# A change to a kernel

A Trainium2 kernel in raw Bass. Each change is traced through the code before it is run; then its result is given, and at the end why.

## The inputs

From the reference program:

~~~python
kernel_name = 'mk_gnn_resnorm_d1_gnn_r8_3713f8'
_drawn_inputs = setup_inputs
def setup_inputs(seed: int=0):
    np.random.seed(seed)
    _w = jnp.asarray
    def _rec_inputs():
        import jax
        import jax.numpy as jnp
        _gk = jax.random.key(seed)
        x = -0.000202 + 1 * jax.random.normal(jax.random.fold_in(_gk, 1), (6250, 128), jnp.float32)
        src = jax.random.randint(jax.random.fold_in(_gk, 2), (200000,), 0, 6250, jnp.int32)
        dst = jnp.minimum((6250 * jax.random.uniform(jax.random.fold_in(_gk, 3), (200000,)) ** 2.0).astype(jnp.int32), 49999)
        _o = jnp.argsort(dst, stable=True)
        src = src[_o]
        dst = dst[_o]
        edge_attr_64 = -7.08334e-05 + 0.999895 * jax.random.normal(jax.random.fold_in(_gk, 11), (200000, 64), jnp.float32)
        return (x, src, dst, edge_attr_64)
    x, src, dst, edge_attr_64 = _rec_inputs()
    def _L0_gnn_setup():
        import jax, jax.numpy as jnp
        import numpy as np
        N = 6250
        E = 75000
        HID = 128
        EDIM = 64
        BN_EPS = 1e-05
        key = jax.random.key(seed)
        ks = jax.random.split(key, 10)
        s = 1.0 / np.sqrt(HID)
        se = 1.0 / np.sqrt(EDIM)
        return {'x': jax.random.normal(ks[0], (N, HID), jnp.float32), 'edge_attr': jax.random.normal(ks[1], (E, EDIM), jnp.float32), 'We': jax.random.uniform(ks[2], (EDIM, HID), jnp.float32, -se, se), 'be': jnp.zeros((HID,), jnp.float32), 'W1': jax.random.uniform(ks[3], (HID, HID), jnp.float32, -s, s), 'b1': jnp.zeros((HID,), jnp.float32), 'W2': jax.random.uniform(ks[4], (HID, HID), jnp.float32, -s, s), 'b2': jnp.zeros((HID,), jnp.float32), 'gamma': jnp.ones((HID,), jnp.float32), 'beta': jnp.zeros((HID,), jnp.float32), 'eps': jnp.zeros((), jnp.float32), 'edge_index': jax.random.randint(ks[5], (2, E), 0, N, jnp.int32)}
    _L0_gnn_all = _L0_gnn_setup()
    _L0_gnn_in = {k: v for k, v in _L0_gnn_all.items() if k in ('We', 'be', 'W1', 'b1', 'W2', 'b2', 'gamma', 'beta', 'eps')}
    del _L0_gnn_all
    return {'x': x, 'src': src, 'dst': dst, 'edge_attr_64': edge_attr_64, 'L0_gnn_We': _L0_gnn_in['We'], 'L0_gnn_be': _L0_gnn_in['be'], 'L0_gnn_W1': _L0_gnn_in['W1'], 'L0_gnn_b1': _L0_gnn_in['b1'], 'L0_gnn_W2': _L0_gnn_in['W2'], 'L0_gnn_b2': _L0_gnn_in['b2'], 'L0_gnn_gamma': _L0_gnn_in['gamma'], 'L0_gnn_beta': _L0_gnn_in['beta'], 'L0_gnn_eps': _L0_gnn_in['eps']}
def setup_inputs(seed=0):
    import zlib
    import numpy as np
    out = dict(_drawn_inputs(seed))
    spreads = {'L0_gnn_be': (0.0, 0.1),
     'L0_gnn_b1': (0.0, 2.0),
     'L0_gnn_b2': (0.0, 2.0),
     'L0_gnn_gamma': (1.0, 0.2),
     'L0_gnn_beta': (0.0, 0.1)}
    factors = {}
    for name, (base, spread) in spreads.items():
        noise = np.random.default_rng([zlib.crc32(name.encode()), seed]).standard_normal(out[name].shape)
        drawn = base * np.exp(spread * noise) if base else spread * noise
        out[name] = jnp.asarray(drawn.astype(out[name].dtype))
    for name, factor in factors.items():
        out[name] = (out[name] * factor).astype(out[name].dtype)
    return out
~~~

## The kernel

This version passes the check below. Parts that the changes do not touch are left out, as marked.

~~~python
import concourse.bass as bass
from concourse import mybir
from contextlib import ExitStack
def gine_layer_kernel(
    nc: bass.Bass,
    x: bass.AP,
    xt: bass.AP,
    src_loop: bass.AP,
    src_row: bass.AP,
    src_col: bass.AP,
    dst_tiles: bass.AP,
    dst_last: bass.AP,
# ... lines 13 to 23 left out
):
# ... lines 25 to 31 left out
    P = 128
    N, HID = x.shape
    EDIM, E = eat.shape
# ... lines 35 to 37 left out
    WIN = 64
# ... lines 39 to 43 left out
    RING = ROUND // 2
# ... lines 45 to 54 left out
    assert 0 <= LASTT < GROUP and REST > 0 and src_loop.shape[0] == ITERS * SPANS and STEPS % TURN == 0
    NBLK = -(-N // P)
    SUB = 112
    NSUB = 2 * -(-N // (2 * SUB))
    BANKW = 512
    GBLK = -(-GROUPS // P)
    PIECE = -(-NSUB // 4)
    PIECES = [(b, min(PIECE, NSUB - b)) for b in range(0, NSUB, PIECE)]
# ... lines 63 to 68 left out
    NPAIR = NSUB // 2
# ... lines 70 to 79 left out
    UNBIASED = 10
    CLOSE = 11
    BANKS = (3, 7, 4)
    assert NPAIR == NTILE * PAIRS and CAP * PAIRS == P
    VISIT = [[] for _ in range(VISITS)]
    for k in range(NB):
        t = 0
        for d, count in enumerate(SHARE[k]):
            VISIT[(FIRST[k] + d) % VISITS] += [(-((FIRST[k] + d) // VISITS), k, t + e) for e in range(count)]
            t += count
        assert t == NTILE
    def ring_of(p):
        return (p % NSTEP) % 3 if p % NSTEP < NSTEP - 4 else (p % NSTEP - (NSTEP - 4)) % 2
    def distance(of, p, length):
        return next(d for d in range(1, length + 1) if of((p - d) % length) == of(p))
    def set_of(k):
        return k % 2
    FAR = 8192.0
    CH = 484
    EARLY = 12
    EARLY_STEPS = 3
# ... lines 101 to 109 stand in the diff
    ctx = ExitStack()
    with ctx:
        def sb(name, shape, dt=fp32):
            return ctx.enter_context(nc.sbuf_tensor(name, shape, dt))
        def sem(name):
            return ctx.enter_context(nc.semaphore(name))
        accT = sb("accT", [HID, N + WIN])
        ea = [sb(f"ea{h}", [P, SPAN * 2 * P]) for h in range(PARTS)]
        xg = sb("xg", [P, RING, GROUP, HID])
        msg = sb("msg", [P, TURN, 2 * GROUP, HID])
        hot = sb("hot", [P, TURN, 2 * GROUP, WIN])
        idxb = [sb(f"idxb{h}", [P, TILES], i32) for h in range(SPANS)]
        idx_last = sb("idx_last", [P, GROUP], i32)
        rel = sb("rel", [P, FULL + 1])
        base = sb("base", [P, GROUPS])
        basei = sb("basei", [P, GROUPS], i32)
        over = sb("over", [P, 2])
        overT = sb("overT", [1, 1])
        flag = sb("flag", [1, 2], i32)
        flagf = sb("flagf", [1, 4])
        iota_i = sb("iota_i", [P, P], i32)
        ident = sb("ident", [P, P])
        epsc = sb("epsc", [P, 3])
        ones = sb("ones", [P, P])
        wea = sb("wea", [K, HID])
        we2 = sb("we2", [2 * EDIM, HID])
        beb = sb("beb", [P, HID])
        w1s = sb("w1s", [HID, HID])
        w2s = sb("w2s", [HID, HID])
        par = sb("par", [HID, 5])
        b1s, b2s, gms, bts, eps1 = (par[:, j:j + 1] for j in range(5))
        x3 = sb("x3", [P, NSUB, 3, HID], bf16)
        x3f = x3[:, :, :, :].rearrange("p b a h -> p (b a h)").bitcast(fp32)
        xT = x3f[:, 0:N]
        node = sb("node", [P, NBLK], i32)
        tri = sb("tri", [P, P], bf16)
        onesb = sb("onesb", [P, P], bf16)
        identh = sb("identh", [P, P], f16)
        winS = sb("winS", [P, HID])
        starts = sb("starts", [P, NPAIR], bf16)
        nodeu = sb("nodeu", [P, 2])
        oh = sb("oh", [P, HALF, NPAIR], bf16)
        ohlow = sb("ohlow", [P, HALF, NPAIR], bf16)
        prod = sb("prod", [P, HALF, NPAIR])
        rank = sb("rank", [P, HALF])
        late = sb("late", [P, HALF])
        slot = sb("slot", [P, HALF], f16)
        rk = sb("rk", [P, HALF, CAP], bf16)
        slotS = sb("slotS", [P, 2, EDGES], f16)
        iota = sb("iota", [P, WIN])[:, :]
        nodes = sb("nodes", [P, NBLK])[:, :]
        lowS = sb("lowS", [NPAIR, CAP], f16)
        lowB = sb("lowB", [P, 2, NPAIR * CAP], f16)
# ... lines 163 to 175 stand in the diff
        least = hot_all[:, FULL + 1:FULL + 1 + GROUPS]
        leastT = hot_all[:, FULL + 1 + GROUPS:FULL + 1 + GROUPS + GBLK]
        diag = hot_all[:, 2048:2048 + GBLK * P].rearrange("p (b n) -> p b n", n=P)
        assert FULL + 1 + GROUPS + GBLK <= 2048
        halves = hot_all[:, :].bitcast(bf16)
        NCOL = NB * ITERS * HALF
        start_of = halves[:, 0:NCOL]
        low_of = halves[:, 512:512 + NCOL]
        near = hot_all[:, 512:512 + NCOL].rearrange("p (m c) -> p m c", c=HALF)
        part_of = hot_all[:, 512 + NCOL:512 + 2 * NCOL].rearrange("p (m c) -> p m c", c=HALF)
        TBLK = LOOPED * GROUP // P
        TREST = LOOPED * GROUP - TBLK * P
        src_all = hot_all[:, 2560:2560 + (TBLK + 1) * P].bitcast(i32).rearrange("p (b e) -> p b e", e=P)
        src_f = hot_all[:, 4224:4224 + (TBLK + 1) * P].rearrange("p (b e) -> p b e", e=P)
        TABLE0 = 4288
        table = hot_all[:, TABLE0:TABLE0 + LOOPED * GROUP].bitcast(i32)
        assert TABLE0 + LOOPED * GROUP <= N
        assert 512 + 2 * NCOL <= FULL + 1 and 2560 + (TBLK + 1) * P <= 4224 and 4224 + (TBLK + 1) * P <= N and 0 < TREST
        assert all(g % 3 == 2 for g in SORTED) and ROUND % 3 == 0
        SEL1 = NPAIR * 2 * CAP
        SEL2 = NTILE * EDGES
        spare = iota_all[:, :].bitcast(bf16)
# ... lines 198 to 200 left out
        assert 4096 + SEL1 + SEL2 <= 2 * TABLE0 and 4800 + SEL1 + SEL2 <= 2 * NSUB * HID and 4 * BANK + NTILE * 3 * HID <= 4800
        rows3 = iota_all[:, 2 * BANK:2 * BANK + NTILE * 3 * HID // 2].bitcast(bf16)\
# ... lines 203 to 205 left out
        g_xg = sb("g_xg", [P, HID])
        g_msg = sb("g_msg", [P, HID])
        g_dst = sb("g_dst", [P, 4])
        g_far = sb("g_far", [P, 2])
        ps = ctx.enter_context(nc.psum_tensor("ps", [P, 8, BANK], fp32))
        cum = ps[:, 6, 384:384 + HALF * NPAIR].rearrange("p (t b) -> p t b", t=HALF)
        low_at = ps[0:NPAIR, 6, 468:468 + CAP]
        slot_at = ps[:, 6, 0:EDGES]
        found = ps[:, 5, 0:EDGES].rearrange("p (t n) -> p t n", t=HALF)
        def ps_lin(half, j):
            return ps[:, j // 2, (2 * half + j % 2) * HID:(2 * half + j % 2 + 1) * HID]
# ... lines 217 to 220 left out
        def lin_of(q, half):
            if shared_out(q):
                return ps[:, 0:2, 2 * half * HID:2 * (half + 1) * HID]
            return ps[:, side(q, half), :].rearrange("p (b n) -> p b n", b=2)
        ps_win = ps[:, 2, 0:HID]
        ps_turned = ps[:, 2, HID:2 * HID]
        ps_end = ps[:, 3, 0:WIN]
        def ps_rows(p):
            return ps[:, BANKS[ring_of(p)], 0:3 * HID]
# ... lines 230 to 291 left out
        s_relu = [sem("s_relu"), sem("s_relu_pool")]
# ... lines 293 to 298 left out
        s_shift = sem("s_shift")
        s_y = [sem(f"s_y{n}") for n in range(len(BATCHES))]
        s_out = sem("s_out")
        xb = nc.dram_tensor("xb", [N, HID], fp32, kind="Internal").ap()
# ... lines 303 to 306 left out
        assert SPAN == 5 and PARTS == 2 and ROUND % 10 == 0
        def stores(q):
            return 16 * (1 + (q == NQ - 1 and N % SUB > 0))
# ... lines 310 to 345 left out
                return sum(within(j, ROUND - 1) for j in range(i)) + within(i, g)
            return i * within(i, ROUND - 1) + (within(0, ROUND - 1) - within(i, ROUND - 1) + within(i, g))
        def run(eng, iteration):
            for i in range(ITERS):
                iteration(i)
        def closing(i, q):
            return isinstance(i, int) and i == ITERS - 1 and q >= CLOSE
        def flags_at(i, q):
            return closing(i, q) and q == CLOSE + 2
        def flags(eng):
            eng.wait_ge(s_flag, 2)
            return (eng.value_load(flag[0:1, 0:1], min_val=0, max_val=1),
                    eng.value_load(flag[0:1, 1:2], min_val=0, max_val=1))
        def early(i, q):
            if not closing(i, q):
                return []
            return [c for c in range(EARLY) if c * EARLY_STEPS // EARLY == q - CLOSE]
        ENDS = [[h for h in range(2, SPANS + 2) if ((h - 1) * SPAN - 1) // 2 == q] for q in range(STEPS)]
        LATE = LOOPED - 2 * (STEPS - CLOSE) - 2
        def bank1(c):
            return 4 if c < EARLY else 4 + c % 2
        def bank2(c):
# ... lines 368 to 375 stand in the diff
                sp.dma_start(idxb[h][:, :], src_loop[SPANS * i + h]).then_inc(s_idx[h], 16)
            def load_ea(i, h):
                at = (SPANS * i + h) * (TILES * P)
                for c, to, e0, n in RUNS[h % PARTS]:
                    sp.dma_start(ea[h % PARTS][c * EDIM:(c + 1) * EDIM, to:to + n], eat[:, at + e0:at + e0 + n])\
                      .then_inc(s_ea[h % PARTS], 16)
            sp.dma_start(idxb[0][:, :], src_loop[0]).then_inc(s_idx[0], 16)
            sp.dma_start(dsti[:, 0:FULL], dst_tiles).then_inc(s_dst, 16)
            sp.dma_start(dsti[0:REST, FULL:FULL + 1], dst_last).then_inc(s_dst, 16)
            whole = TBLK * P * P
            sp.dma_start(src_all[:, 0:TBLK, :], src_col[0:whole, :].rearrange("(b p e) o -> p b (e o)", p=P, e=P))\
              .then_inc(s_src, 16)
            sp.dma_start(src_all[0:TREST, TBLK, :], src_col[whole:whole + TREST * P, :].rearrange("(p e) o -> p (e o)", e=P))\
              .then_inc(s_src, 16)
            for h in range(1, SPANS):
                load_idx(0, h)
            load_ea(0, 0)
            load_ea(0, 1)
            for j, r in LAST:
                e0 = LAST_E0 + j * P
                sp.dma_start(idx_last[0:r, j:j + 1], src_col[e0:e0 + r, :]).then_inc(s_last, 16)
            def keep_lifted(q):
                a, b = PIECES[q][0], sum(PIECES[q])
                whole = min(b, N // SUB)
                sp.wait_ge(s_lifted, q + 1)
                sp.dma_start(xb[a * SUB:whole * SUB, :].rearrange("(b p) h -> p b h", p=SUB), xrow[0:SUB, a:whole, :])\
                  .then_inc(s_xb[q], 16)
                if whole < b:
                    sp.dma_start(xb[whole * SUB:N, :], xrow[0:N - whole * SUB, whole, :]).then_inc(s_xb[q], 16)
            def spread_lows(j, k):
                b = batch(j, k)
                wait_apart(sp, s_low, b + 1)
                if not isinstance(b, int) or b:
                    wait_apart(sp, s_lowB, 16 * b)
                sp.dma_start(lowD.rearrange("o (b r) -> (o b) r", r=CAP), lowS[:, :]).then_inc(s_lowD, 16)
                old = prior(j, k)
                if old is not None:
                    wait_apart(sp, s_sel1, old + 1)
                wait_apart(sp, s_lowD, 16 * (b + 1))
                sp.dma_start(lowB[:, set_of(k), :], lowD.partition_broadcast(P)).then_inc(s_lowB, 16)
            def span(i, h):
                wait_apart(sp, s_lin, i * ROUND + (h - 1) * SPAN)
# ... lines 418 to 421 left out
                for g in range(ahead * SPAN, (ahead + 1) * SPAN):
                    wait_apart(sp, s_xg[g % RING], gathered(j - 1, g))
# ... lines 424 to 435 left out
                                span(i, h)
                        elif not isinstance(i, int) or i + 1 < ITERS:
                            span(i + 1, h - SPANS)
                    for j, k in phase(i, q, 3):
                        spread_lows(j, k)
            run(sp, iteration)
            sp.wait_ge(s_lin, (SPANS * ITERS - 1) * SPAN)
            sp.dma_start(ea[0][0:EDIM, 0:2 * P], eat[:, LAST_E0:LAST_E0 + 2 * P]).then_inc(s_ea[0], 16)
            sp.dma_start(ea[0][EDIM:2 * EDIM, 0:E - LAST_E0 - 2 * P], eat[:, LAST_E0 + 2 * P:E]).then_inc(s_ea[0], 16)
            sp.wait_ge(s_flag, 1)
            general = sp.value_load(flag[0:1, 0:1], min_val=0, max_val=1)
            with sp.If(general > 0):
                def tile(t, r, n):
                    wait_apart(sp, g_sum, n * len(SPLIT))
                    sp.dma_start(g_idx[0:r, :], src_col[bass.ds(t * P, r), :]).then_inc(g_load, 16)
                    sp.dma_start(g_ea[0:EDIM, 0:r], eat[:, bass.ds(t * P, r)]).then_inc(g_load, 16)
                sp.dma_start(g_idx[0:P, :], src_col[0:P, :]).then_inc(g_load, 16)
                sp.dma_start(g_ea[0:EDIM, 0:P], eat[:, 0:P]).then_inc(g_load, 16)
                with sp.Fori(1, FULL) as t:
                    tile(t, P, t)
# ... lines 456 to 468 stand in the diff
            pool.iota(iota_i[:, :], pattern=[[1, P]], base=0, channel_multiplier=0).then_inc(s_const, 1)
            pool.iota(node[:, :], pattern=[[P, NBLK]], base=0, channel_multiplier=1).then_inc(s_const, 1)
            pool.wait_ge(s_const, 3)
            pool.affine_select(out=ident[:, :], in_=ident[:, :], compare_op=ALU.not_equal, fill=1.0,
                               base=0, pattern=[[-1, P]], channel_multiplier=1).then_inc(s_const, 1)
            def gather(slot, j, rows, index, done, of):
                pool.indirect_dma_start(
                    out=xg[0:rows, slot, j, :], out_offset=None, in_=of,
                    in_offset=bass.IndirectOffsetOnAxis(ap=index, axis=0)).then_inc(done, 16)
            def iteration(i):
                for g in range(ROUND):
                    h, at = divmod(g * GROUP, TILES)
                    biased = not isinstance(i, int) or i > 0 or g >= UNBIASED
                    listed = 0 < i < ITERS - 1
                    if i == 1 and g == 0:
                        wait_apart(pool, s_table, 1)
                    if at == 0 and not listed:
                        wait_apart(pool, s_idx[h], 16 if i == 0 else 32)
                    if isinstance(i, int) and i == 0 and g == UNBIASED:
                        for q in range(NQ):
# ... lines 489 to 493 left out
                        index = table[:, t:t + 1] if listed else idxb[h][:, at + j:at + j + 1]
                        gather(g % RING, j, P, index, s_xg[g % RING], xb if biased else x)
            run(pool, iteration)
            pool.wait_ge(s_last, 16 * len(LAST))
            pool.wait_ge(s_pre, LOOPED - RING + 1)
            for j, r in LAST:
                gather(0, j, r, idx_last[0:r, j:j + 1], s_xg[0], xb)
            pool.wait_ge(s_flag, 1)
            general = pool.value_load(flag[0:1, 0:1], min_val=0, max_val=1)
            with pool.If(general > 0):
                pool.wait_ge(s_h2[0], EARLY)
                pool.iota(iota_all[:, 0:N].bitcast(i32), pattern=[[1, N]], base=0, channel_multiplier=0)\
                    .then_inc(g_const, 1)
                def tile(r, n):
                    wait_apart(pool, g_load, (n + 1) * 32)
                    pool.indirect_dma_start(
                        out=g_xg[0:r, :], out_offset=None, in_=x,
                        in_offset=bass.IndirectOffsetOnAxis(ap=g_idx[0:r, :], axis=0)).then_inc(g_gat, 16)
                with pool.Fori(0, FULL) as t:
                    tile(P, t)
                tile(REST, FULL)
# ... lines 515 to 525 stand in the diff
            act.activation(epsc[:, 1:2], epsc[:, 0:1], ACT.Sqrt)
            act.dma_start(wea[0:EDIM, :], we).then_inc(s_we, 16)
            act.dma_start(wea[EDIM:K, :], be).then_inc(s_we, 16)
            act.dma_start(eps1, eps.partition_broadcast(P)).then_inc(s_we, 16)
            for c in range(2):
                act.dma_start(we2[c * EDIM:(c + 1) * EDIM, :], we).then_inc(s_we, 16)
            act.dma_start(beb[:, :], be.partition_broadcast(P)).then_inc(s_we, 16)
            whole = N // SUB
            act.wait_ge(s_pro, 2)
            act.dma_start(xrow[0:SUB, 0:whole, :], x[0:whole * SUB, :].rearrange("(b p) h -> p b h", p=SUB))\
               .then_inc(s_xrow, 16)
            act.dma_start(xrow[0:N - whole * SUB, whole, :], x[whole * SUB:N, :]).then_inc(s_xrow, 16)
            act.dma_start(accT[:, 0:N], xt).then_inc(s_xt, 16)
            for j, v in enumerate((b1, b2, gamma, beta)):
                act.dma_start(par[:, j:j + 1], v).then_inc(s_small, 16)
            act.dma_start(w1s[:, :], w1).then_inc(s_small, 16)
            act.dma_start(w2s[:, :], w2).then_inc(s_small, 16)
            def hidden(c, z):
                act.wait_ge(s_m1[z], c + 1)
                if c >= 2:
                    act.wait_ge(s_m2[z], c - 1)
                w = CHUNKS[c][1]
                act.activation(h1[:, c % 2, 0:w], ps[:, bank1(c), 0:w], ACT.Relu, bias=b1s).then_inc(s_h1[z], 1)
            def second(c, z):
                act.wait_ge(s_m2[z], c + 1)
                c0, w = CHUNKS[c]
                act.activation(h2[:, c0:c0 + w], ps[:, bank2(c), 0:w], ACT.Identity, bias=b2s)\
                   .then_inc(s_h2[z], 1)
            def part(q, which):
# ... lines 555 to 559 left out
                act.activation(x3[0:SUB, a:b, which, :], xrow[0:SUB, a:b, :], ACT.Copy).then_inc(s_part[which], 1)
# ... lines 561 to 585 left out
            def clip(n, q, half):
                act.wait_ge(s_pre, n + 1)
                to = msg[:, q % TURN, half * GROUP:(half + 1) * GROUP, :]
                act.activation(to, to, ACT.Relu).then_inc(s_msg, 1)
            held = []
            def iteration(i):
                head = isinstance(i, int) and i == 0
                for q in range(STEPS):
                    pair, n = i * STEPS + q, i * ROUND + 2 * q
                    if closing(i, q) and q == CLOSE:
                        act.wait_ge(s_st1, at_step(ITERS - 1, K1, NTILE - 1) + 1)
                        act.dma_start(xT, xt).then_inc(s_xt, 16)
# ... lines 598 to 607 left out
                    for c in early(i, q):
# ... lines 609 to 611 left out
                        if c:
                            second(c - 1, 0)
                    if closing(i, q) and q == CLOSE + EARLY_STEPS:
                        second(EARLY - 1, 0)
# ... lines 616 to 621 left out
            for q in range(-PRELUDE, 0):
# ... lines 623 to 625 left out
                if q == 2 - PRELUDE:
# ... lines 627 to 630 left out
                    act.activation(accT[:, 0:N], accT[:, 0:N], ACT.Copy, scale=eps_plus1).then_inc(s_init, 1)
# ... lines 632 to 639 left out
                for j, k, t in visit(0, 2 * q + 1):
                    keep_rows(j, k, t)
            run(act, iteration)
            general, redo = held
            keep_sums(LOOPED // 2 - 1)
            act.wait_ge(s_pre, LASTG + 1)
            k = LASTG // 2 % TURN
            act.activation(msg[:, k, 0:LASTT, :], msg[:, k, 0:LASTT, :], ACT.Relu).then_inc(s_msg, 1)
            act.activation(msg[0:REST, k, LASTT, :], msg[0:REST, k, LASTT, :], ACT.Relu).then_inc(s_msg, 1)
            with act.If(redo > 0):
                act.wait_ge(s_st, EARLY)
                for c in range(EARLY):
                    hidden(c, 1)
                    second(c, 1)
            for c in range(EARLY, len(CHUNKS)):
                hidden(c, 0)
                if c > EARLY:
                    second(c - 1, 0)
            second(len(CHUNKS) - 1, 0)
            act.wait_ge(s_bn, 1)
            act.activation(bn_sd, bn_var, ACT.Sqrt, bias=epsc[:, 0:1]).then_inc(s_sd, 1)
# ... lines 661 to 668 stand in the diff
                act.wait_ge(s_var, n + 1)
                act.activation(ln[:, DEV, b0:b0 + nb], ln[:, VAR, b0:b0 + nb], ACT.Sqrt, bias=epsc[:, 2:3],
                               scale=1.0 / HID).then_inc(s_lsd, 1)
            normed(0)
            normed(1)
            deviation(0)
            normed(2)
            for n, (b0, nb) in enumerate(BATCHES):
                if n + 3 < BY_ACT:
                    normed(n + 3)
                if n + 1 < len(BATCHES):
# ... lines 680 to 688 stand in the diff
            done = [0]
            def step(ins):
                done[0] += 1
                ins.then_inc(s_pro, 1)
                dve.wait_ge(s_pro, done[0])
            dve.memset(epsc[:, 2:3], EPS / 4)
            step(dve.memset(epsc[:, 0:1], EPS))
            step(dve.memset(xrow[:, NSUB - 1, :], 0.0))
            dve.wait_ge(s_we, 16 * 6)
# ... lines 698 to 704 stand in the diff
            dve.tensor_copy(rel[0:REST, FULL:FULL + 1], dsti[0:REST, FULL:FULL + 1])
            step(dve.tensor_copy(rel[:, 0:FULL], dsti[:, 0:FULL]))
            dve.tensor_reduce(least[:, 0:LOOPED], rel[:, 0:LOOPED * GROUP].rearrange("p (g t) -> p g t", t=GROUP),
                              AX.X, ALU.min)
            if LASTT:
                step(dve.tensor_reduce(least[:, LASTG:GROUPS], rel[:, LOOPED * GROUP:FULL], AX.X, ALU.min))
            step(dve.tensor_tensor(least[0:REST, LASTG:GROUPS], least[0:REST, LASTG:GROUPS],
                                   rel[0:REST, FULL:FULL + 1], ALU.min))
            dve.nop().then_inc(s_tr, 1)
            dve.wait_ge(s_tr, 2)
            for b in range(GBLK):
                w = min(P, GROUPS - b * P)
                last = dve.tensor_reduce(leastT[0:w, b:b + 1], ps[0:w, b, 0:P], AX.X, ALU.min)
            step(last)
            dve.wait_ge(s_const, 4)
            for b in range(GBLK):
                last = dve.tensor_scalar(diag[:, b, :], ident[:, :], leastT[:, b:b + 1], None, ALU.mult)
            last.then_inc(s_tr, 1)
            dve.wait_ge(s_src, 32)
            dve.tensor_copy(src_f[0:TREST, TBLK, :], src_all[0:TREST, TBLK, :])
            dve.tensor_copy(src_f[:, 0:TBLK, :], src_all[:, 0:TBLK, :]).then_inc(s_srcf, 1)
            dve.wait_ge(s_tr, 4)
            step(dve.tensor_copy(base[:, :], ps[:, 4, 0:GROUPS]))
# ... lines 728 to 741 left out
            def settle():
                dve.wait_ge(s_tr, 7)
                step(dve.tensor_reduce(overT[0:1, 0:1], ps[0:1, 7, 0:P], AX.X, ALU.max))
# ... lines 745 to 750 left out
            def constants():
                dve.wait_ge(s_const, 4)
                dve.tensor_tensor(tri[:, :], iota_i[:, :], node[:, 0:1].to_broadcast([P, P]), ALU.is_gt)
                dve.tensor_copy(identh[:, :], ident[:, :])
                dve.memset(onesb[:, :], 1.0)
                dve.tensor_scalar(starts[:, :], iota[:, 0:NPAIR], float(CAP), None, ALU.mult)
                dve.tensor_copy(nodeu[:, 0:1], nodes[:, 0:1])
                dve.tensor_scalar(nodeu[:, 1:2], nodes[:, 0:1], float(SUB), None, ALU.add)
            def split_sources():
                dve.wait_ge(s_srcT, 1)
                pair = 2.0 * SUB
                dve.tensor_copy(table, ps[:, 3:7, :].rearrange("p a n -> p (a n)")[:, 0:LOOPED * GROUP]).then_inc(s_table, 1)
                source = ps[:, 3:7, :].rearrange("p a n -> p (a n)")[:, 0:LOOPED * GROUP]\
                    .rearrange("p (m c) -> p m c", c=CYCLE)[:, :, CYCLE - HALF:CYCLE]
                step(dve.tensor_scalar(near, source, 0.5 - SUB, 1.0 / pair, ALU.add, ALU.mult))
                step(dve.tensor_scalar_add(part_of, near, 12582912.0))
                step(dve.tensor_scalar_add(part_of, part_of, -12582912.0))
                dve.scalar_tensor_tensor(out=low_of.rearrange("p (m c) -> p m c", c=HALF), in0=part_of, scalar=-pair, in1=source,
                                         op0=ALU.mult, op1=ALU.add)
                step(dve.tensor_scalar(start_of.rearrange("p (m c) -> p m c", c=HALF), part_of, float(CAP), None, ALU.mult))
# ... lines 771 to 781 left out
            def add_x(i, g, n):
# ... lines 783 to 792 left out
                add = dve.tensor_tensor(both, lin_of(q, half), xg[:, g % RING, :, :].rearrange("p (b t) h -> p b (t h)", b=2),
                                        ALU.add)
                if isinstance(i, int) and i == 0 and g < UNBIASED:
                    add.then_inc(s_unbiased, 1)
                    dve.wait_ge(s_unbiased, n + 1)
                    own = by_pool(i, g)
                    add = dve.tensor_tensor(to[:, 0:own, :], to[:, 0:own, :],
                                            beb[:, :].unsqueeze(1).to_broadcast([P, own, HID]), ALU.add)
                add.then_inc(s_pre, 1)
# ... lines 802 to 810 left out
            def ranks(j, k):
# ... lines 812 to 816 left out
                dve.tensor_tensor(prod[:, :, :], cum, oh[:, :, :], ALU.mult).then_inc(s_own, 1)
                dve.tensor_tensor(ohlow[:, :, :], oh[:, :, :],
                                  low_of[:, bass.ds(c0, HALF)].unsqueeze(2).to_broadcast([P, HALF, NPAIR]), ALU.mult)
                dve.wait_ge(s_own, b * 3 + 1)
                dve.tensor_reduce(rank[:, :], prod[:, :, :], AX.X, ALU.add).then_inc(s_own, 1)
                dve.wait_ge(s_own, b * 3 + 2)
                dve.tensor_tensor(slot[:, :], rank[:, :], start_of[:, bass.ds(c0, HALF)], ALU.add)
# ... lines 824 to 826 left out
                dve.tensor_scalar(late[:, :], rank[:, :], float(CAP), FAR, ALU.is_ge, ALU.mult).then_inc(s_own, 1)
                dve.wait_ge(s_own, b * 3 + 3)
                dve.tensor_tensor(rel[:, bass.ds(t0, HALF)], rel[:, bass.ds(t0, HALF)], late[:, :], ALU.add)\
# ... lines 830 to 847 left out
            def lift(q):
                a, b = PIECES[q][0], sum(PIECES[q])
                dve.wait_ge(s_xrow, 32)
                dve.tensor_tensor(xrow[0:SUB, a:b, :], xrow[0:SUB, a:b, :],
                                  beb[0:SUB, :].unsqueeze(1).to_broadcast([SUB, b - a, HID]), ALU.add).then_inc(s_lifted, 1)
            def remains(q, which):
# ... lines 854 to 857 left out
                to = xrow[0:SUB, a:b, :] if which == 0 else x3[0:SUB, a:b, 2, :]
                dve.tensor_tensor(to, xrow[0:SUB, a:b, :], x3[0:SUB, a:b, which, :], ALU.subtract)\
                   .then_inc(s_rest[which], 1)
            def add_window(n, half, at):
                if not isinstance(n, int) or n:
                    dve.wait_ge(s_acc, n)
                dve.tensor_tensor(accT[:, bass.ds(at, WIN)], accT[:, bass.ds(at, WIN)],
                                  ps_turned[:, half * WIN:(half + 1) * WIN], ALU.add).then_inc(s_acc, 1)
            held = []
            def iteration(i):
                head = isinstance(i, int) and i == 0
                for q in range(STEPS):
                    pair, n = i * STEPS + q, i * ROUND + 2 * q
                    if q % 5 == 0:
                        skip = 2 if head and q == 0 else 0
                        _, base_of = nc.values_load_multi_w_load_instructions(
                            basei[0:1, bass.ds(n - 2 + skip, 10 - skip)], engines=[mybir.EngineType.DVE],
                            min_val=0, max_val=N - 1,
                            skip_runtime_bounds_check_because="each is the least dst of a group, a row of out")
# ... lines 877 to 908 left out
            def stats(c, z):
                c0, w = CHUNKS[c]
                dve.wait_ge(s_h2[z], c + 1)
                dve.bn_stats(bnst[:, c, :], h2[:, c0:c0 + w]).then_inc(s_st, 1)
# ... lines 913 to 942 left out
            for j, r in LAST:
                last = dve.tensor_tensor(msg[0:r, k, j, :], ps_lin(0, j)[0:r, :], xg[0:r, 0, j, :], ALU.add)
            last.then_inc(s_pre, 1)
            at = [dve.value_load(basei[0:1, bass.ds(m, 1)], min_val=0, max_val=N - 1) for m in (n - 2, n - 1, n)]
# ... lines 947 to 951 left out
            dve.tensor_tensor(accT[:, bass.ds(at[2], WIN)], accT[:, bass.ds(at[2], WIN)], ps_end, ALU.add).then_inc(s_acc, 1)
            with dve.If(general > 0):
# ... lines 954 to 956 left out
                dve.tensor_copy(iota_all[:, 0:N], iota_all[:, 0:N].bitcast(i32)).then_inc(g_const, 1)
                dve.wait_ge(g_const, 3)
                OWN = 10
                def tile(t, g, r, n):
# ... lines 961 to 964 left out
                    dve.tensor_scalar(g_far[0:r, 0:1], rel[0:r, bass.ds(t, 1)], FAR, -FAR, ALU.is_ge, ALU.mult)\
                       .then_inc(g_vec, 1)
                    wait(2)
                    dve.tensor_tensor(g_far[0:r, 1:2], rel[0:r, bass.ds(t, 1)], g_far[0:r, 0:1], ALU.add)\
                       .then_inc(g_vec, 1)
                    wait(3)
                    dve.tensor_scalar(g_dst[0:r, 1:2], g_far[0:r, 1:2], base[0:r, bass.ds(g, 1)], 1.0,
                                      ALU.add, ALU.add).then_inc(g_vec, 1)
                    wait(4)
                    dve.tensor_tensor(g_dst[0:r, 2:3], g_dst[0:r, 0:1], g_dst[0:r, 1:2], ALU.mult).then_inc(g_vec, 1)
# ... lines 975 to 977 left out
                    dve.tensor_scalar(hot_all[0:r, :], iota_all[0:r, 0:N], g_dst[0:r, 3:4], None, ALU.is_equal)
                    dve.wait_ge(g_lin, n + 1)
                    dve.wait_ge(g_gat, (n + 1) * 16)
                    dve.tensor_tensor(g_msg[0:r, :], ps[0:r, 7, 0:HID], g_xg[0:r, :], ALU.add).then_inc(g_vec, 1)
                    wait(7)
                    dve.tensor_scalar_max(g_msg[0:r, :], g_msg[0:r, :], 0.0).then_inc(g_vec, 1)
                    for m, (a, b) in enumerate(SPLIT):
                        dve.wait_ge(g_sum, n * len(SPLIT) + m + 1)
                        c0, c1 = a * BANK, min(N, b * BANK)
                        dve.tensor_tensor(accT[:, c0:c1], accT[:, c0:c1],
                                          ps[:, 0:b - a, :].rearrange("p a n -> p (a n)")[:, 0:c1 - c0], ALU.add)\
# ... lines 989 to 995 left out
            with dve.If(redo > 0):
                for c, (c0, w) in enumerate(CHUNKS[0:EARLY]):
                    dve.wait_ge(s_h2[1], c + 1)
                    last = dve.bn_stats(bnst[:, c, :], h2[:, c0:c0 + w])
                last.then_inc(s_redone, 1)
                dve.wait_ge(s_redone, 1)
            for c in range(EARLY, len(CHUNKS)):
                stats(c, 0)
            dve.wait_ge(s_st, len(CHUNKS))
            done[0] = len(CHUNKS)
            def stat(ins):
                done[0] += 1
                ins.then_inc(s_st, 1)
                dve.wait_ge(s_st, done[0])
            dve.bn_aggr(bn[:, 0:2], bnst[:, :, :].rearrange("p a b -> p (a b)")).then_inc(s_bn, 1)
            dve.wait_ge(s_bn, 1)
            dve.wait_ge(s_sd, 1)
            stat(dve.reciprocal(bn_inv, bn_sd))
            stat(dve.scalar_tensor_tensor(out=bn_scale, in0=bn_inv, scalar=0.5, in1=gms, op0=ALU.mult, op1=ALU.mult))
            stat(dve.tensor_tensor(bn_prod, bn_scale, bn_mean, ALU.mult))
            dve.scalar_tensor_tensor(out=bn_shift, in0=bts, scalar=0.5, in1=bn_prod, op0=ALU.mult, op1=ALU.subtract)\
               .then_inc(s_bn, 1)
            for n in range(len(BATCHES) + 1):
                if n < len(BATCHES):
# ... lines 1020 to 1027 stand in the diff
                    dve.wait_ge(s_lsd, n)
                    dve.reciprocal(ln[:, INV, c0:c0 + cb], ln[:, DEV, c0:c0 + cb]).then_inc(s_inv, 1)
                if n < len(BATCHES):
                    dve.wait_ge(s_stat, 3 * n + 1)
                    me, qe, mo, qo = (lnst[:, b0:b0 + nb, j] for j in (1, 2, 4, 5))
                    m, v, u = (ln[:, j, b0:b0 + nb] for j in (MEAN2, VAR, TEMP))
                    dve.tensor_tensor(u, me, mo, ALU.subtract)
                    dve.tensor_tensor(m, me, mo, ALU.add)
                    dve.tensor_tensor(v, qe, qo, ALU.add).then_inc(s_stat, 1)
                if n:
                    dve.wait_ge(s_inv, n)
                    dve.scalar_tensor_tensor(out=ln[:, SHIFT, c0:c0 + cb], in0=ln[:, MEAN2, c0:c0 + cb],
                                             scalar=-0.5, in1=ln[:, INV, c0:c0 + cb], op0=ALU.mult, op1=ALU.mult)\
                       .then_inc(s_shift, 1)
                if n < len(BATCHES):
                    dve.wait_ge(s_stat, 3 * n + 2)
                    dve.scalar_tensor_tensor(out=u, in0=u, scalar=HID / 4.0, in1=u, op0=ALU.mult, op1=ALU.mult)\
                       .then_inc(s_stat, 1)
                    dve.wait_ge(s_stat, 3 * n + 3)
                    dve.tensor_tensor(v, v, u, ALU.add).then_inc(s_var, 1)
# ... lines 1048 to 1055 stand in the diff
        def _(pe):
            pe.wait_ge(s_const, 4)
            pe.wait_ge(s_tr, 1)
            for b in range(GBLK):
                w = min(P, GROUPS - b * P)
                last = pe.transpose(ps[0:w, b, 0:P], least[:, b * P:b * P + w], ident[:, :])
            last.then_inc(s_tr, 1)
            pe.wait_ge(s_tr, 3)
            for b in range(GBLK):
                w = min(P, GROUPS - b * P)
                last = pe.matmul(ps[:, 4, b * P:b * P + w], ones[:, :], diag[:, b, 0:w], start=True, stop=True)
            last.then_inc(s_tr, 1)
            pe.wait_ge(s_tr, 5)
            pe.wait_ge(s_srcf, 1)
            pe.transpose(ps[:, 3 + TBLK // 4, TBLK % 4 * P:TBLK % 4 * P + TREST], src_f[0:TREST, TBLK, :], ident[0:TREST, 0:TREST])
            for b in range(TBLK):
                last = pe.transpose(ps[:, 3 + b // 4, b % 4 * P:(b % 4 + 1) * P], src_f[:, b, :], ident[:, :])
            last.then_inc(s_srcT, 1)
            pe.wait_ge(s_we, 16 * 6)
            def linear(q):
                for half, j in ALL[shared_out(q)]:
                    if shared_out(q):
                        c, part, at, to = j // 2, half, (2 * GE, 0)[half] + j % 2 * P, ps_lin(half, j)
                    else:
                        c, part, at = side(q, half), q % 5 // 3, START[q % 5] + j * P
                        to = ps[:, c, j * HID:(j + 1) * HID]
                    rows = slice(c * EDIM, (c + 1) * EDIM)
                    last = pe.matmul(to, ea[part][rows, at:at + P], we2[rows, :], start=True, stop=True)
                last.then_inc(s_lin, 2)
            def linear_last():
                for j, r in LAST:
                    rows, at = slice(j // 2 * EDIM, (j // 2 + 1) * EDIM), j % 2 * P
                    last = pe.matmul(ps_lin(0, j)[0:r, :], ea[0][rows, at:at + r], we2[rows, :], start=True, stop=True)
# ... lines 1089 to 1102 left out
            def turn(pair):
                pe.wait_ge(s_winS, pair + 1)
                pe.transpose(ps_turned, winS[:, :], ident[:, :]).then_inc(s_turned, 1)
# ... lines 1106 to 1125 left out
            def pick(j, k, t):
# ... lines 1127 to 1134 left out
                for u in range(2):
                    for c in range(PAIRS):
                        m = t * PAIRS + c
                        last = pe.matmul(ps_rows(p)[c * CAP:(c + 1) * CAP, :], sel1[set_of(k)][0:SUB, u, m, :],
                                         x3[0:SUB, 2 * m + u, :, :].rearrange("p a h -> p (a h)"),
# ... lines 1140 to 1155 left out
            def iteration(i):
                head = isinstance(i, int) and i == 0
                for q in range(STEPS):
# ... lines 1159 to 1191 left out
                    if closing(i, q) and q == CLOSE:
                        pe.wait_ge(s_tr, 6)
                        pe.transpose(ps[0:1, 7, 0:P], over[:, 0:1], ident[:, :]).then_inc(s_tr, 1)
                    if flags_at(i, q):
                        held.extend(flags(pe))
            def first_product(c, z):
# ... lines 1198 to 1200 left out
                pe.matmul(ps[:, bank1(c), 0:w], w1s[:, :], accT[:, c0:c0 + w], start=True, stop=True)\
                  .then_inc(s_m1[z], 1)
            def second_product(c, z):
# ... lines 1204 to 1209 left out
                pe.matmul(ps[:, bank2(c), 0:w], w2s[:, :], h1[:, c % 2, 0:w], start=True, stop=True)\
# ... lines 1211 to 1237 left out
            with pe.If(general > 0):
# ... lines 1239 to 1241 left out
                def tile(r, n, first):
# ... lines 1243 to 1245 left out
                    pe.matmul(ps[0:r, 7, 0:HID], g_ea[:, 0:r], wea[:, :], start=True, stop=True).then_inc(g_lin, 1)
                    pe.wait_ge(g_vec, n * OWN + 8)
                    for m, (a, b) in enumerate(SPLIT):
                        if m:
                            pe.wait_ge(g_vec, n * OWN + 8 + m)
                        for q in range(a, b):
                            w = min(BANK, N - q * BANK)
                            last = pe.matmul(ps[:, q - a, 0:w], g_msg[0:r, :], hot_all[0:r, q * BANK:q * BANK + w],
                                             start=True, stop=True)
                        last.then_inc(g_sum, 1)
                tile(P, 0, True)
                with pe.Fori(1, FULL) as t:
                    tile(P, t, False)
                tile(REST, FULL, False)
                pe.wait_ge(g_vec, (FULL + 1) * OWN)
            with pe.If(redo > 0):
                pe.wait_ge(s_acc, GROUPS)
                pe.wait_ge(s_h2[0], EARLY)
                for c in range(EARLY):
                    first_product(c, 1)
                    second_product(c, 1)
                pe.wait_ge(s_h2[1], EARLY)
            pe.wait_ge(s_acc, GROUPS)
            for c in range(EARLY, len(CHUNKS)):
                first_product(c, 0)
# ... lines 1271 to 1281 stand in the diff
                for m, (c0, cb) in enumerate(BATCHES):
                    if (c0 + cb - 1) // 4 >= b0 // 4 - 8 and c0 // 4 <= (b0 + nb - 1) // 4 - 8:
                        pe.wait_ge(s_y[m], 1 + (shared(m) > 0))
                rows(n, False)
            pe.wait_ge(s_xt, 32)
            x_rows(0)
            for c in range(EARLY, len(CHUNKS)):
                second_product(c, 0)
            for n in range(1, 3):
                x_rows(n)
            pe.wait_ge(s_h2[0], len(CHUNKS))
            x_rows(3)
            for n in range(len(BATCHES)):
                if n < BY_ACT:
                    pe.wait_ge(s_relu[0], n + 1)
                else:
                    pe.wait_ge(s_relu[1], n - BY_ACT + 1)
                rows(n, True).then_inc(s_zt, 1)
                if 4 <= n + 1 < len(BATCHES):
                    x_rows(n + 1)
def kernel(**inputs):
# ... lines 1303 to 1306 left out
    P, TILES, PARTS = 128, 20, 2
# ... lines 1308 to 1342 left out
~~~

## The check

Each version is built for the chip and then run in the instruction-level simulator with its race detector on. The run must end, and the outputs must be finite and agree with the reference within bounds. A version can fail by a data race, a semaphore race, a deadlock, NaN or inf, wrong values, a read of memory that it has not written, or a refusal by the build. The simulator fills memory that was never written with NaN and refuses most reads of bytes that still belong to an earlier tile. The race detector takes semaphore waits and drains, with what follows from them, as order. Queue order serves between TensorE's matmuls and transposes, except in the row-tile case below; on another engine it does not order a compute instruction's write after an earlier compute instruction's read, whatever the distance. It also counts as data races, when nothing orders them, two engines on one PSUM bank and 32-partition quadrant, reads included; two matmuls from different row tiles of one tiling mode into one bank and quadrant; and two Pool instructions in which different Q7 cores both read or both write the same 16 partitions, the cores being counted from each operand's start partition. A wait on an engine's compute instruction covers its earlier compute instructions. Most reads of SBUF or PSUM bytes last written under another tensor's name are refused, padding included.

## Change 1, to the kernel above

~~~diff
--- before.py
+++ after.py
@@ -101,9 +101,11 @@
     EARLY_N = EARLY * CH
     TAIL = (N - EARLY_N) // 4 * 2
     CHUNKS = [(c * CH, CH) for c in range(EARLY)] + [(EARLY_N, TAIL), (EARLY_N + TAIL, N - EARLY_N - TAIL)]
-    BATCHES = [(0, 4), (4, 8), (12, 8), (20, 8), (28, 8), (36, 8), (44, 5)]
+    OB = 50
+    OP = N // OB
+    BATCHES = [(0, 4), (4, 8), (12, 8), (20, 8), (28, 8), (36, 8), (44, 6)]
     BY_ACT = 4
-    assert BATCHES[-1][0] + BATCHES[-1][1] == NBLK and N < FAR and NSUB * SUB - N < SUB
+    assert BATCHES[-1][0] + BATCHES[-1][1] == OB and OB * OP == N and OP <= P and N < FAR and NSUB * SUB - N < SUB
     BANK = BANKW
     WALL = -(-N // BANK)
     SPLIT = [(0, 7), (7, WALL)]
@@ -163,13 +165,13 @@
         bnst = sb("bnst", [HID, len(CHUNKS), 6])
         bn = sb("bn", [HID, 8])
         bn_mean, bn_var, bn_sd, bn_inv, bn_scale, bn_prod, bn_shift, eps_plus1 = (bn[:, j:j + 1] for j in range(8))
-        lnst = sb("lnst", [P, NBLK, 6])
-        ln = sb("ln", [P, 6, NBLK])
+        lnst = sb("lnst", [P, OB, 6])
+        ln = sb("ln", [P, 6, OB])
         MEAN2, VAR, DEV, INV, SHIFT, TEMP = range(6)
         hot_all = sb("hot_all", [P, N])
         iota_all = sb("iota_all", [P, NSUB * HID])
         h2 = hot_all
-        y = iota_all[:, 0:NBLK * HID].rearrange("p (b h) -> p b h", h=HID)
+        y = iota_all[:, 0:OB * HID].rearrange("p (b h) -> p b h", h=HID)
         xrow = iota_all[:, :].rearrange("p (b h) -> p b h", h=HID)
         h1 = iota_all[:, 0:2 * BANK].rearrange("p (k n) -> p k n", k=2)
         dsti = hot_all[:, 0:FULL + 1].bitcast(i32)
@@ -368,8 +370,10 @@
             return 5 if c < EARLY else 6 + c % 2
         def shared(n):
             return (0, 0, 4, 0, 4, 4, 1)[n]
-        def zt(b, rows):
-            return ps[0:rows, b // 4 % 8, b % 4 * P:(b % 4 + 1) * P]
+        def spread(m):
+            return m[:, 0:N].rearrange("h (p b) -> h p b", b=OB)
+        def zt(b):
+            return ps[0:OP, b // 4 % 8, b % 4 * P:(b % 4 + 1) * P]
         @block.sync
         def _(sp):
             def load_idx(i, h):
@@ -456,13 +460,9 @@
                 tile(FULL, REST, FULL)
             for n, (b0, nb) in enumerate(BATCHES):
                 sp.wait_ge(s_y[n], 1 + (shared(n) > 0))
-                whole = nb if (b0 + nb) * P <= N else nb - 1
-                sp.dma_start(out[b0 * P:(b0 + whole) * P, :].rearrange("(b p) h -> p b h", p=P),
-                             y[:, b0:b0 + whole, :]).then_inc(s_out, 16)
-                if whole < nb:
-                    rows = N - (b0 + whole) * P
-                    sp.dma_start(out[(b0 + whole) * P:N, :], y[0:rows, b0 + whole, :]).then_inc(s_out, 16)
-            sp.wait_ge(s_out, 16 * (len(BATCHES) + (N % P > 0)))
+                sp.dma_start(out.rearrange("(p b) h -> p b h", b=OB)[:, b0:b0 + nb, :], y[0:OP, b0:b0 + nb, :])\
+                  .then_inc(s_out, 16)
+            sp.wait_ge(s_out, 16 * len(BATCHES))
         @block.gpsimd
         def _(pool):
             pool.memset(ident[:, :], 0.0).then_inc(s_const, 1)
@@ -515,11 +515,11 @@
             pool.wait_ge(s_bn, 2)
             for n in range(BY_ACT, len(BATCHES)):
                 b0, nb = BATCHES[n]
-                a, b = b0 * P, min(N, (b0 + nb) * P)
-                pool.tensor_scalar(accT[:, a:b], h2[:, a:b], bn_scale, bn_shift, ALU.mult, ALU.add)\
+                z, h = spread(accT)[:, :, b0:b0 + nb], spread(h2)[:, :, b0:b0 + nb]
+                pool.tensor_scalar(z, h, bn_scale, bn_shift, ALU.mult, ALU.add)\
                     .then_inc(s_lift, 1)
                 pool.wait_ge(s_lift, n - BY_ACT + 1)
-                pool.tensor_scalar_max(accT[:, a:b], accT[:, a:b], 0.0).then_inc(s_relu[1], 1)
+                pool.tensor_scalar_max(z, z, 0.0).then_inc(s_relu[1], 1)
         @block.scalar
         def _(act):
             act.wait_ge(s_pro, 1)
@@ -661,8 +661,7 @@
             act.wait_ge(s_bn, 2)
             def normed(n):
                 b0, nb = BATCHES[n]
-                a, b = b0 * P, min(N, (b0 + nb) * P)
-                act.activation(accT[:, a:b], h2[:, a:b], ACT.Relu, scale=bn_scale, bias=bn_shift)\
+                act.activation(spread(accT)[:, :, b0:b0 + nb], spread(h2)[:, :, b0:b0 + nb], ACT.Relu, scale=bn_scale, bias=bn_shift)\
                    .then_inc(s_relu[0], 1)
             def deviation(n):
                 b0, nb = BATCHES[n]
@@ -680,9 +679,8 @@
                     deviation(n + 1)
                 act.wait_ge(s_shift, n + 1)
                 for b in range(b0, b0 + nb - shared(n)):
-                    r = min(P, N - b * P)
-                    last = act.activation(y[0:r, b, :], zt(b, r), ACT.Identity,
-                                          scale=ln[0:r, INV, b:b + 1], bias=ln[0:r, SHIFT, b:b + 1])
+                    last = act.activation(y[0:OP, b, :], zt(b), ACT.Identity,
+                                          scale=ln[0:OP, INV, b:b + 1], bias=ln[0:OP, SHIFT, b:b + 1])
                 last.then_inc(s_y[n], 1)
         @block.vector
         def _(dve):
@@ -698,7 +696,7 @@
             step(dve.tensor_scalar_add(eps_plus1, eps1, 1.0))
             dve.memset(accT[:, N:N + WIN], 0.0).then_inc(s_init, 1)
             dve.memset(ones[:, :], 1.0)
-            dve.memset(lnst[:, NBLK - 1, :], 0.0)
+            dve.memset(lnst[:, :, :], 0.0)
             dve.memset(leastT[:, :], 0.0)
             dve.wait_ge(s_dst, 32)
             step(dve.memset(least[:, LASTG:GROUPS], float(N)))
@@ -1020,8 +1018,7 @@
                     b0, nb = BATCHES[n]
                     dve.wait_ge(s_zt, n + 1)
                     for b in range(b0, b0 + nb):
-                        r = min(P, N - b * P)
-                        last = dve.bn_stats(lnst[0:r, b, :], zt(b, r))
+                        last = dve.bn_stats(lnst[0:OP, b, :], zt(b))
                     last.then_inc(s_stat, 1)
                 if n:
                     c0, cb = BATCHES[n - 1]
@@ -1048,8 +1045,7 @@
                 if n and shared(n - 1):
                     dve.wait_ge(s_shift, n)
                     for b in range(c0 + cb - shared(n - 1), c0 + cb):
-                        r = min(P, N - b * P)
-                        last = dve.tensor_scalar(y[0:r, b, :], zt(b, r), ln[0:r, INV, b:b + 1], ln[0:r, SHIFT, b:b + 1],
+                        last = dve.tensor_scalar(y[0:OP, b, :], zt(b), ln[0:OP, INV, b:b + 1], ln[0:OP, SHIFT, b:b + 1],
                                                  ALU.mult, ALU.add)
                     last.then_inc(s_y[n - 1], 1)
         @block.tensor
@@ -1271,11 +1267,10 @@
             def rows(n, second):
                 b0, nb = BATCHES[n]
                 for b in range(b0, b0 + nb):
-                    r = min(P, N - b * P)
-                    of = accT if second else xT
-                    last = pe.matmul(zt(b, r), of[:, b * P:b * P + r], ident[:, :], is_transpose=True,
+                    of = spread(accT if second else xT)
+                    last = pe.matmul(zt(b), of[:, :, b], ident[:, :], is_transpose=True,
                                      start=not second and b % 4 == 0,
-                                     stop=second and (b % 4 == 3 or b == NBLK - 1))
+                                     stop=second and (b % 4 == 3 or b == OB - 1))
                 return last
             def x_rows(n):
                 b0, nb = BATCHES[n]
~~~

### Trace

1. The hunks in order.
 - Constants: `OB = 50`, `OP = N // OB` = 125; the last batch becomes `(44, 6)`; the assert is rewritten.
 - `lnst`, `ln` and `y` go from 49 to 50 blocks.
 - `spread` is added (column p*50+b seen as [p, b]); `zt(b)` now has 125 partitions.
 - Store: one DMA per batch, and the final `s_out` wait changes.
 - Pool: `z`, `h` become strided views of `accT` and `h2`.
 - ACT: `normed` is strided; the y loop runs on `0:OP`.
 - DVE: `lnst` is memset whole; `bn_stats` and the shared `tensor_scalar` run on `0:OP`.
 - PE: `rows` takes `of[:, :, b]`; `stop` is at `OB - 1`.

2. Constants. N = 6250 and 50*125 = 6250, OP = 125 ≤ 128, 44+6 = 50. NSUB = 2*ceil(6250/224) = 56, and 56*112-6250 = 22 < 112. The assert holds. `y` needs 50*128 = 6400 columns of `iota_all`, which has 7168. `lnst` and `ln` grow by 24 bytes per partition each, which is small.

3. Does block 49 of `y`, columns 6272..6399 of `iota_all`, overlap a late user? The name known to reach there is `xrow`. Its readers are SP's stores to `xb`, ACT's copies in `part` and DVE's `lift` and `remains`. ACT and DVE write `y` only after `s_shift`, which follows `s_zt` from PE's later transposes. DVE has waited on `s_part` and `s_xb` in `remains`, and a wait on a DVE instruction covers its earlier ones and what DVE had waited for, so this is ordered.

4. Stores. Each batch sends `y[0:OP, b0:b0+nb, :]` to rows p*50+b, columns 0..127. The union over b = 0..49 and p = 0..124 is every row once. Seven DMAs give 112 = `16 * len(BATCHES)`. Each store waits `s_y[n]` at `1 + (shared(n) > 0)`, that is 1 for batches 0, 1 and 3 and 2 for the others; ACT gives one and DVE the other. The counts agree.

5. Are partitions 125..127 read unwritten? `me, qe, mo, qo` take `lnst[:, ...]` on all 128 partitions while `bn_stats` writes 125. The new `dve.memset(lnst[:, :, :], 0.0)` fills them, and the DVE `step` waits that follow cover it. Their variance is 0, the square root is of a positive epsilon, and the reciprocal is finite. Nothing later uses those rows of `y`. Closed by the memset.

6. Strided normalisation. ACT batches 0..3 write b = 0..27, Pool batches 4..6 write b = 28..49. Columns p*50+b are disjoint in bytes for different b, so the interleaved writers never meet. Both start after `s_bn` reaches 2, when all of `h2` exists and the first products have read `accT`. Pool's second instruction reads the first's result after `s_lift` at 1, 2, 3. Each Q7 core stays on its own partitions. Operands are SBUF fp32 with free dims [125, nb], legal for both engines.

7. PE. For b = 0 the operand is `of[:, :, 0]`, 128 partitions by 125 elements at step 50, and the output is 125 partitions by 128 in bank 0. `xT` is whole because of `pe.wait_ge(s_xt, 32)`. For second passes, batch n of `accT` is covered by `s_relu[0] >= n+1` or `s_relu[1] >= n-3`, which is exactly its strided columns. The accumulation flags: `start` at b%4 == 0 clears the bank's bits, blocks 1..3 then overwrite, and the second pass adds. For the last bank, b = 48 starts, b = 49 overwrites its own clear columns, and `stop` falls on 49. Correct sums.

8. Bank reuse by `x_rows`. Batch 4 (28..35) spans group 7..8 and needs batch 0; batch 5 (36..43) spans 9..10 and needs batch 1; batch 6 (44..49) spans 11..12, minus 8 gives 3..4, and needs batch 2 (12..19, groups 3..4). The printed condition picks these, with the count `1 + (shared(m) > 0)`. PE never overwrites an unread bank.

9. Two readers per batch. ACT evacuates `range(b0, b0 + nb - shared(n))`, DVE evacuates `range(c0 + cb - shared(n - 1), c0 + cb)`. `shared` is `(0, 0, 4, 0, 4, 4, 1)`, unchanged. Do ACT and DVE keep to separate banks?
 - Batch 2: ACT 12..15 in bank 3, DVE 16..19 in bank 4.
 - Batch 4: ACT 28..31 in bank 7, DVE 32..35 in bank 0.
 - Batch 5: ACT 36..39 in bank 1, DVE 40..43 in bank 2.
 - Batch 6 before the change, with nb = 5: ACT 44..47 in bank 3, DVE 48 in bank 4. Separate.
 - Batch 6 now, with nb = 6: ACT 44..48, DVE 49. Block 48 is at 48//4%8 = 4, columns 0..127; block 49 is at 49//4%8 = 4, columns 128..255. Same bank.

10. Is that pair ordered? ACT: `act.wait_ge(s_shift, n + 1)` with n = 6, so 7, then five activations, then `s_y[6]`. DVE at loop index n = 7: `dve.wait_ge(s_shift, n)`, also 7, then the `tensor_scalar` on `zt(49)`. Both are released by the same increment. DVE does not wait on `s_y[6]`, nor ACT on anything from DVE after `s_shift` = 7. Both span partitions 0..124, all four quadrants. The page on PSUM in the Trainium skill says ScalarE and VectorE on one bank and quadrant at once collide even when both read and even on disjoint columns. The pair is unordered on every schedule.

11. Other banks in flight there: DVE's `bn_stats` of batch 6 reads banks 3 and 4 while ACT may still be in batch 5's bank 1; no meeting. Batch 5's DVE share comes from the same engine.

12. Weighing. Layout, counts, accumulation and initialisation close. The one fault is that batch 6 grew to six blocks while one shared block leaves its bank split between ACT (48) and DVE (49), with no order. The expected result is a PSUM bank conflict in the race detector, at the very end of the kernel; no build rule or wait is broken before that.

Verdict before the run: it fails with a data race (chance of passing: 4 in 100).

### Result

The version failed with a data race.

~~~text
PsumBankConflict: PSUM bank conflict (core 0): Activation READ(ps) and the earlier DVE READ(ps) both use PSUM bank 4, partitions 0-31, and nothing orders them: the earlier instruction is DVE instruction #3363 and engine Activation is only synchronized with DVE instructions through #3362.
Prior Instruction I-20845 : DVE TensorScalarPtr wait:S[s_shift]>=7 out=[dt.float32@iota_all_set+6272:[[7168, 125], [1, 128]]] in=[dt.float32@ps_set+2176:[[4096, 125], [1, 128]], dt.float32@ln_set+199:[[300, 125], [1, 1]], dt.float32@ln_set+249:[[300, 125], [1, 1]]] op0=AluOpType.mult reverse0=False op1=AluOpType.add reverse1=False apply_transpose=False is_tensor_scalar_addr=False is_scalar_tensor_tensor=False is_tensor_tensor_scan=False negate_second_output=False  update:S[s_y6]++1
Current Instruction I-11505 : ACT Activation out=[dt.float32@iota_all_set+6144:[[7168, 125], [1, 128]]] in=[dt.float32@ps_set+2048:[[4096, 125], [1, 128]], dt.float32@ln_set+248:[[300, 125], [1, 1]], dt.float32@ln_set+198:[[300, 125], [1, 1]], 0] func=ActivationFunctionType.Identity  update:S[s_y6]++1
~~~

## Trying a fix

Steps 9 and 10 found this: the Activation reads block 48 at `ps_set+2048`, DVE #3363 reads block 49 at `ps_set+2176`, both bank 4, unordered after `s_shift` 7. The six-block batch `(44, 6)` needs `shared(6)` to be 2, giving DVE both blocks.

~~~diff
--- before.py
+++ after.py
@@ -370,5 +370,5 @@
             return 5 if c < EARLY else 6 + c % 2
         def shared(n):
-            return (0, 0, 4, 0, 4, 4, 1)[n]
+            return (0, 0, 4, 0, 4, 4, 2)[n]
         def spread(m):
             return m[:, 0:N].rearrange("h (p b) -> h p b", b=OB)
~~~

ACT then takes blocks 44 to 47, all in bank 3, and DVE takes 48 and 49, both in bank 4, so the last batch again splits at a bank edge. Every wait tests only `shared(n) > 0`, and the `s_y[6]` increments stay at two. The bytes written cover the same six blocks. The remaining risk is a fault after this point, such as the new store pattern or a value error, which looks small. Chance of passing: 92 in 100.

The patched version passed the check.

The pass confirms that moving block 48 to DVE removes the reported conflict and that no second fault shows in the simulator; the patched version was not run on a chip. The patch cures the fault: it adds no wait and keeps the whole change, giving up nothing but ACT's share of one block. In the forecast, "Every wait tests only `shared(n) > 0`" is too wide: the counts of the `s_y` waits and the condition around DVE's `dve.wait_ge(s_shift, n)` use `shared` in that way, but `act.wait_ge(s_shift, n + 1)` does not use it.

## Why change 1 failed

The deciding rule is the race detector's, and the Trainium skill's PSUM page agrees: ScalarE and VectorE on one bank and quadrant at once collide, reads included, with wrong data and status 1004. Before the change, the split of the last batch at a bank boundary was the protection. On a chip the run would be spoiled whenever the reads overlap; no chip run is shown.

The trace in hindsight. The verdict before the run was right; steps 9 and 10 decided it, and they hold. One step gives a false reason. Step 11 says that during the `bn_stats` of batch 6 "ACT may still be in batch 5's bank 1". ACT enters batch 5 only at `s_shift` 6, which DVE gives in loop turn n = 6 after it has waited for that `bn_stats` with `s_stat` at 19. ACT can by then be in batch 4's bank 7 at most, so the conclusion, no meeting, stands. Step 3 rested partly on left-out lines. The patched version's pass settles the simulator's doubts on steps 3 to 8, not the chip.

To carry over. When the block count of a batch changes, recompute which PSUM bank each block falls in and check that the split between ScalarE and VectorE still lies on a bank boundary, or that a wait orders the two engines where they share a bank and quadrant, since their unordered accesses there, two reads included, can collide.
